# A change to a kernel

A Trainium2 kernel in Tile. Each change is traced through the code before it is run; then its result is given, and at the end why.

## The inputs

From the reference program:

~~~python
kernel_name = 'mk_prb_d1_jaxref_r2_1632b0'
~~~

The reference program's inputs, by name, type and shape:

~~~text
L0_attn_x: float32 [8, 1024, 512]
L0_attn_wq: float32 [512, 16, 32]
L0_attn_wk: float32 [512, 16, 32]
L0_attn_wv: float32 [512, 16, 32]
L0_attn_wo: float32 [512, 512]
L0_attn_omega: float32 [128, 32]
L0_attn_ln1_g: float32 [512]
L0_attn_ln1_b: float32 [512]
L0_attn_w1: float32 [512, 2048]
L0_attn_b1: float32 [2048]
L0_attn_w2: float32 [2048, 512]
L0_attn_b2: float32 [512]
L0_attn_ln2_g: float32 [512]
L0_attn_ln2_b: float32 [512]
L0_ffn_W_r: float32 [512, 512]
L0_ffn_W_k: float32 [512, 512]
L0_ffn_W_v: float32 [512, 512]
L0_ffn_mu_r: float32 [512]
L0_ffn_mu_k: float32 [512]
~~~

## The kernel

This version passes the check below.

~~~python
import heapq
import math
from contextlib import ExitStack
from itertools import islice
import concourse.bass as bass
import concourse.tile as tile
from concourse import mybir
from concourse._compat import with_exitstack
F32 = mybir.dt.float32
F16 = mybir.dt.float16
I32 = mybir.dt.int32
AF = mybir.ActivationFunctionType
ALU = mybir.AluOpType
AX = mybir.AxisListType
PSUM = bass.MemoryType.PSUM
DRAM = bass.MemoryType.DRAM
NB, S, D = 8, 1024, 512
H, HK, M = 16, 32, 128
FF = 2048
NG = 4
BLK = 512
XO = 16
NBK = NB * S // BLK
SX = 4.0
SW = 256.0
SV = 4.0
SU = 16.0
SG = 16.0
SKA = 4.0
KSC = 32.0 ** -0.25
EPSP = 0.375
LNA = math.log(EPSP / (1e-6 * 128.0 ** 0.5))
ZSUM = 2.0 ** 8
BF16 = mybir.dt.bfloat16
QLO = ['p', 'v', 'p', 'v']
BF16 = mybir.dt.bfloat16
NU = NB * 8
KPOOL = {"v", "skk", "e2", "ekh", "ekl", "kvp0", "kvp1", "kvp2", "kvp3", "kvb0", "kvb1", "kvb2", "kvb3",
         "xt", "nbL", "mvL", "mxk", "bik", "nsqk", "kvr", "kvz", "eps"}
CPOOL = {"xb", "mx4", "xs", "df", "xm", "kr", "rsg"}
QPOOL = {"xq", "skq", "eq", "pq", "nm", "rc", "ot", "oT", "mxq", "biq", "nsqq", "zq", "epq", "w1s"}
U2_BUFS = 6
WPOOL = {"v": 4, "q": 1}
LASTF = 10
CM0 = 6
TK = 72.55
TQ = 72.6
TC = 78.8
TM = 81.6
QT = (0.68, 0.77, 0.86, 0.95)
QDT = (0.27, 0.49)
QDF = (0.45, 0.75)
QF = (0.10, 0.30, 0.52, 0.90)
@with_exitstack
def block_kernel(ctx, tc, x, wq, wk, wv, wo, om3, ln1_g, ln1_b, w1, b1, w2, b2,
                 ln2_g, ln2_b, wr, wkk, wvv, mu_r, mu_k, out):
    nc = tc.nc
    dram = ctx.enter_context(tc.tile_pool(name="dram", bufs=1, space=DRAM))
    xn_d = [dram.tile([128, D], F32, name=f"xnd{i}") for i in range(NB * 8)]
    xt_d = [dram.tile([128, 2, 4, BLK], F16, name=f"xtd{i}") for i in range(NBK)]
    w1_d = [dram.tile([128, 2, 4, 128], F16, name=f"w1d{i}") for i in range(16)]
    w2_d = [dram.tile([128, 2, 512], F16, name=f"w2d{i}") for i in range(16)]
    z_d = [dram.tile([128, NG, 2, 4, 33], F16, name=f"zd{i}") for i in range(NB)]
    ep_d = [dram.tile([128, NG, 4, 33], F32, name=f"epd{i}") for i in range(NB)]
    ff_d = [dram.tile([128, D], F32, name=f"ffd{i}") for i in range(NB * 8)]
    pmm = ctx.enter_context(tc.tile_pool(name="pmm", bufs=2, space=PSUM))
    mem = {"n": 0}
    def mmt(shape, name):
        mem["n"] += 1
        if "px" in mem and mem["n"] % 3 == 0:
            return mem["px"].tile(shape, F32, name=name, tag="mm")
        return pmm.tile(shape, F32, name=name, tag="mm")
    wp = ctx.enter_context(tc.tile_pool(name="wA", bufs=1))
    sp = ctx.enter_context(tc.tile_pool(name="spA", bufs=2))
    low = ExitStack()
    early = ExitStack()
    proj = ExitStack()
    last = ExitStack()
    qctx = ExitStack()
    mctx = ExitStack()
    pools = {}
    P = {}
    pin = {"pe": None}
    def open_k():
        pools["wk"] = early.enter_context(tc.tile_pool(name="wK", bufs=1, side="right"))
        pools["k"] = early.enter_context(tc.tile_pool(name="spK", bufs=2, side="right"))
    def open_c():
        pools["wc"] = low.enter_context(tc.tile_pool(name="wC", bufs=1))
        pools["c"] = low.enter_context(tc.tile_pool(name="spC", bufs=2))
    def open_q():
        early.close()
        pools["wq"] = qctx.enter_context(tc.tile_pool(name="wQ", bufs=1, side="right"))
        pools["q"] = qctx.enter_context(tc.tile_pool(name="spQ", bufs=2, side="right"))
    def open_m():
        low.close()
        pools["wm"] = mctx.enter_context(tc.tile_pool(name="wM", bufs=1))
        pools["m"] = mctx.enter_context(tc.tile_pool(name="spM", bufs=2))
    def open_p():
        mem["px"] = proj.enter_context(tc.tile_pool(name="pmx", bufs=1, space=PSUM))
        pac = proj.enter_context(tc.tile_pool(name="pac", bufs=1, space=PSUM))
        ppj = proj.enter_context(tc.tile_pool(name="ppj", bufs=2, space=PSUM, side="right"))
        P["pj"] = (ppj, "pj", [128, 2, 4, 128])
        P["ac"] = (pac, "ac", [128, 512])
        mem["ac"] = pst("kac", "ac")
    def after(ins, name):
        tc.add_manual_dep(
            ins, name, mybir.DependencyInfo(mybir.DependencyClass.NoSync, mybir.DependencyReason.DATA),
            reason="issue order",
        )
    def chained(key, r):
        if key in pin:
            if pin[key]:
                after(r.ins, pin[key])
            pin[key] = r.ins.name
        return r
    def mm(*a, **k):
        return chained("pe", nc.tensor.matmul(*a, **k))
    def mm3(ps, stat, mov, sel_s, sel_m):
        n = 0
        for c in range(4):
            for a, w in ((0, 0), (0, 1), (1, 0)):
                mm(ps, sel_s(stat[a], c), sel_m(mov[w], c), start=(n == 0), stop=(n == 11))
                n += 1
    def tail_banks():
        for key in ("act", "dve", "gps", "spq"):
            pin[key] = None
        proj.close()
        del mem["px"]
        pS = last.enter_context(tc.tile_pool(name="pS", bufs=2, space=PSUM, reuse_waits="tile"))
        P["pj"] = (pS, "pS", [128, 1, 4, 128])
        P["ac"] = (pS, "pS", [128, 512])
        mem["acc"] = mctx.enter_context(
            tc.tile_pool(name="pacc", bufs=4, space=PSUM, side="right", reuse_waits="tile")
        )
    def end_banks():
        last.close()
        mem["pw"] = mctx.enter_context(tc.tile_pool(name="pw", bufs=2, space=PSUM, reuse_waits="tile"))
    def st(shape, dt, name, bufs=2, tag=None):
        tag = tag or name
        pool = pools["k"] if tag in KPOOL else pools["c"] if tag in CPOOL else pools["q"] if tag in QPOOL else sp
        return pool.tile(shape, dt, name=name, tag=tag, bufs=bufs)
    def sm_(shape, dt, name, bufs=2, tag=None):
        return pools["m"].tile(shape, dt, name=name, tag=tag or name, bufs=bufs)
    def pst(name, k):
        pool, tag, shape = P[k]
        return pool.tile(shape, F32, name=name, tag=tag)
    def pac_t(name, n, pat=None, at=None, **kw):
        t = pst(name, "ac")[:, 0:n] if at is None else mem["ac"][:, at:at + n]
        return t.rearrange(pat, **kw) if pat else t
    class Pinned:
        def __init__(self, eng, key):
            self.eng, self.key = eng, key
            pin[key] = None
        def __getattr__(self, nm):
            f = getattr(self.eng, nm)
            return lambda *a, **k: chained(self.key, f(*a, **k))
    dve, act, gps, spq = (
        Pinned(nc.vector, "dve"), Pinned(nc.scalar, "act"), Pinned(nc.gpsimd, "gps"), Pinned(nc.sync, "spq")
    )
    def us(t):
        return t / 15.4
    MM3 = 2.56
    def slot_pe(j):
        q = j + 8
        o = 2 if j % 4 in (1, 2) and 0 < j < 59 else 0
        f = j < 4 * NBK
        return [(0.0, MM3 * f), (2.56, MM3 * f), (5.12, MM3 * (j > 0)), (7.68, 0.6 * (q - 1 < NU)),
                (8.28, MM3 * (q + 1 < NU)), (10.84, MM3 * f), (13.4, 0.6 * (q - 1 < NU)), (14.0, MM3 * o),
                (16.56, MM3 * f), (19.12, 0.22 * (q < NU)), (19.34, MM3 * (j > 0)), (21.9, 0.22 * (q < NU)),
                (22.12, MM3 * f), (24.68, 0.22 * (q < NU)), (24.9, MM3 * f), (27.46, 0.22 * (q < NU))]
    warps = {}
    def warp(j, t):
        while t >= 27.68:
            j, t = j + 1, t - 27.68
        if j not in warps:
            r, tab = 0.0, []
            for a, d in slot_pe(j):
                d = max(d, 0.02)
                tab.append((a, r, d))
                r += d
            warps[j] = tab, r
        tab, ln = warps[j]
        a, r, d = [e for e in tab if e[0] <= t + 1e-6][-1]
        nx = min([e[0] for e in tab if e[0] > t + 1e-6], default=27.68)
        return TM + j + (r + (t - a) / (nx - a) * d) / ln
    def Y(j, t):
        return 0 if j is None else (warp(j, t),)
    def stats(pool, t, mv, tag, bufs=2):
        bst = pool.tile([128, 6], F32, name="bst" + tag, tag="bst" + tag, bufs=bufs)
        dve.bn_stats(bst, t)
        dve.bn_aggr(mv, bst)
    def rsqrt(pool, mv, eps, tag, scale=1.0, bufs=2):
        n = mv.shape[1]
        def sm(nm):
            return pool.tile([128, n], F32, name=nm + tag, tag=nm + tag, bufs=bufs)
        v = sm("va")
        dve.tensor_scalar(v, mv[:, :, 1], eps, None, ALU.add)
        y = sm("rs")
        yi = y.bitcast(I32)
        dve.tensor_scalar(yi, v.bitcast(I32), 1, None, ALU.logical_shift_right)
        dve.tensor_scalar(yi, yi, -1, 0x5F3759DF, ALU.mult, ALU.add)
        w = sm("nw")
        dve.tensor_tensor(w, v, y, ALU.mult)
        dve.tensor_tensor(w, w, y, ALU.mult)
        dve.scalar_tensor_tensor(w, w, -10.0 / 3.0, w, ALU.add, ALU.mult)
        dve.scalar_tensor_tensor(y, w, 5.0, y, ALU.add, ALU.mult)
        kap = -3.0 * scale / 16.0
        dve.scalar_tensor_tensor(w, v, kap * 9.0 / 64.0, y, ALU.mult, ALU.mult)
        dve.tensor_tensor(w, w, y, ALU.mult)
        dve.scalar_tensor_tensor(y, w, -3.0 * kap, y, ALU.add, ALU.mult)
        return y
    def ln_stats(pool, ts, eps, tag, scale=1.0, bufs=2):
        n = len(ts)
        mv = pool.tile([128, n, 2], F32, name="mv" + tag, tag="mv" + tag, bufs=bufs)
        for i, t in enumerate(ts):
            stats(pool, t, mv[:, i, :], tag, bufs)
        y = rsqrt(pool, mv, eps, tag, scale, bufs)
        return [(mv[:, i, 0:1], y[:, i:i + 1]) for i in range(n)]
    ones16 = wp.tile([128, 128], F16)
    gps.memset(ones16, 1.0)
    zmean = wp.tile([128, 128], BF16)
    gps.memset(zmean, 1.0 / ZSUM)
    epsc = wp.tile([128, 1], F32)
    gps.memset(epsc, EPSP)
    lnac = wp.tile([128, 1], F32)
    gps.memset(lnac, LNA)
    oms = wp.tile([96, 128], F16)
    mur = wp.tile([128, 4], F32)
    muk = wp.tile([128, 4], F32)
    def consts():
        o3 = sp.tile([96, 128], F32, tag="e", bufs=4, name="o3")
        spq.dma_start(out=o3, in_=om3)
        omf = sp.tile([96, 128], F16, tag="e", bufs=4, name="omf")
        act.activation(omf, o3, AF.Copy, scale=SU)
        oml = sp.tile([96, 128], F16, tag="e", bufs=4, name="oml")
        dve.scalar_tensor_tensor(oml, o3, SU, omf, ALU.mult, ALU.subtract)
        dve.tensor_copy(oms[0:64, :], omf[0:64, :])
        dve.tensor_copy(oms[64:96, :], oml[64:96, :])
        spq.dma_start(out=mur, in_=mu_r)
        spq.dma_start(out=muk, in_=mu_k)
    W = {}
    WSRC = {"v": wv, "k": wk, "q": wq, "fk": wkk, "fr": wr, "fv": wvv, "o": wo}
    def load_w(nm):
        pool = pools["wk"] if nm in "vk" else wp if nm == "q" else pools["wq"] if nm == "o" else pools["wc"]
        wh = pool.tile([128, 4, 512], F16, name="wh" + nm)
        wl = pool.tile([128, 4, 512], F16, name="wl" + nm)
        W[nm] = (wh, wl)
        n = 4 if nm == "v" else 2
        for c0 in range(0, 4, n):
            sts = []
            for c in range(c0, c0 + n):
                t = sp.tile([128, 512], F32, name="wst", tag="e", bufs=4)
                spq.dma_start(out=t, in_=WSRC[nm][c * 128:(c + 1) * 128, :])
                sts.append(t)
            yield 0.35
            for c, t in zip(range(c0, c0 + n), sts):
                act.activation(wh[:, c, :], t, AF.Copy, scale=SW)
                if nm in WPOOL and c < WPOOL[nm]:
                    act.activation(t, t, AF.Copy, scale=SW)
                    gps.tensor_tensor(wl[:, c, :], t, wh[:, c, :], ALU.subtract)
                else:
                    dve.scalar_tensor_tensor(wl[:, c, :], t, SW, wh[:, c, :], ALU.mult, ALU.subtract)
                yield 0.1
    xblk = {}
    xbt = {}
    xst = {}
    xts = {}
    xmv = {}
    vt = {}
    stk = {}
    kst = {}
    nrm = {}
    qst = {}
    kvp = {}
    kvz = {}
    ots = {}
    zq = {}
    xq = {}
    def Lx(i):
        xt = xts[i] = st([128, D], F32, "xt", 6)
        spq.dma_start(out=xt, in_=x[i * 128:(i + 1) * 128, :])
    def Ls(i):
        n, k = divmod(i, 4)
        if k == 0:
            xmv[n] = st([128, 4, 2], F32, "mvL", 2)
        stats(pools["k"], xts[i], xmv[n][:, k, :], "L")
    def Lr(n):
        mv = xmv[n]
        y = rsqrt(pools["k"], mv, 1e-5, "L", SX)
        nb = st([128, 4], F32, "nbL", 2)
        dve.scalar_tensor_tensor(nb, mv[:, :, 0], -1.0, y, ALU.mult, ALU.mult)
        xst[n] = (nb, y)
    def Ln(b, j):
        blk = j // 4
        i = b * 8 + j
        if j % 4 == 0:
            xb = st([128, 2, 4, XO + BLK], F16, "xb", 3)
            if blk == 0:
                gps.memset(xb[:, :, :, XO - 1:XO], 0.0)
            else:
                gps.tensor_copy(
                    xb[:, :, :, XO - 1:XO], xbt[b, blk - 1][:, :, :, XO + BLK - 1:XO + BLK]
                )
            xbt[b, blk] = xb
            xblk[b, blk] = (xb[:, 0], xb[:, 1])
        xb = xbt[b, blk]
        tt = slice((j % 4) * 128 + XO, (j % 4) * 128 + XO + 128)
        xt = xts.pop(i)
        nb, rs = xst[i // 4]
        act.activation(xt, xt, AF.Identity, bias=nb[:, i % 4:i % 4 + 1], scale=rs[:, i % 4:i % 4 + 1])
        yield us(0.65)
        hl = st([128, 2, D], F16, "u2", U2_BUFS)
        act.copy(hl[:, 0, :], xt)
        yield us(0.75)
        gps.tensor_tensor(hl[:, 1, :], xt, hl[:, 0, :], ALU.subtract)
        yield us(2.6)
        spq.dma_start(
            out=xb[:, :, :, tt], in_=hl.rearrange("p z (c k) -> p (z c) k", c=4), transpose=True
        )
        spq.dma_start(out=xn_d[i], in_=xt)
    def xstore(b, blk):
        spq.dma_start(out=xt_d[b * 2 + blk], in_=xbt[b, blk][:, :, :, XO:XO + BLK])
    def V(b, j):
        xp = xblk[b, j // 4]
        tt = slice((j % 4) * 128 + XO, (j % 4) * 128 + XO + 128)
        ps = mmt([128, 512], "psv")
        mm3(ps, xp, W["v"], lambda t, c: t[:, c, tt], lambda t, c: t[:, c, :])
        p3 = ps.rearrange("p (h k) -> p h k", h=H)
        sc = SV / (SX * SW)
        yield us(2.7)
        v = st([128, H, 65], F16, "v", 7)
        vt[b, j] = v
        gps.memset(v[:, :, 32:33], 1.0)
        act.activation(v[:, :, 0:32], p3, AF.Copy, scale=sc)
        yield us(2.3)
        dve.scalar_tensor_tensor(v[:, :, 33:65], p3, sc, v[:, :, 0:32], ALU.mult, ALU.subtract)
    def Lq(b, u):
        blk = u // NG
        xq[b, blk] = st([128, 2, 4, BLK], F16, "xq", 1)
        spq.dma_start(out=xq[b, blk], in_=xt_d[b * 2 + blk])
    def Lz(b):
        z = st([128, NG, 2, 4, 33], F16, "zq", 2)
        spq.dma_start(out=z, in_=z_d[b])
        ep = st([128, NG, 4, 33], F32, "epq", 2)
        spq.dma_start(out=ep, in_=ep_d[b])
        zq[b] = (z, ep)
    def proj_a(kind, b, u, j=None):
        blk, g = divmod(u, NG)
        ps = mmt([128, 512], "psu")
        gs = slice(g * 128, (g + 1) * 128)
        if kind == "k":
            mov, tsl = xblk[b, blk], slice(XO, XO + BLK)
        else:
            t = xq[b, blk]
            mov, tsl = (t[:, 0], t[:, 1]), slice(0, BLK)
        mm3(ps, W[kind], mov, lambda t, c: t[:, c, gs], lambda t, c: t[:, c, tsl])
        sc = KSC * SU / (SX * SW)
        yield us(2.65) if kind == "k" else Y(j, 10.9)
        u2 = st([128, 2, BLK], F16, "u2", U2_BUFS)
        act.activation(u2[:, 0, :], ps, AF.Copy, scale=sc)
        yield us(1.2) if kind == "k" else Y(j, 11.6)
        dve.scalar_tensor_tensor(u2[:, 1, :], ps, sc, u2[:, 0, :], ALU.mult, ALU.subtract)
        yield us(1.2) if kind == "k" else Y(j, 12.5)
        ud = dram.tile([128, 2, BLK], F16, name="ud", tag="ud" + kind, bufs=8)
        spq.dma_start(out=ud, in_=u2)
        stk[kind, b, u] = ud
        uT = st([128, 2, 4, 128], F16, "u2", U2_BUFS)
        spq.dma_start(out=uT, in_=u2.rearrange("p z (t k) -> p (z t) k", t=4), transpose=True)
        nrm[kind, b, u] = uT
    def norm(kind, b, u, j=None):
        uT = nrm[kind, b, u]
        uu = st([128, 4, 4, 32], F32, "e", 4)
        gps.tensor_tensor(uu.rearrange("p t h k -> p t (h k)"), uT[:, 0], uT[:, 1], ALU.add)
        uu = uu.rearrange("p t h k -> p (t h) k")
        yield us(4.0) if kind == "k" else Y(j, 27.68 + 7.2)
        act.activation(uu, uu, AF.Square, scale=1.0 / SU)
        yield us(5.0) if kind == "k" else Y(j, 27.68 + 9.6)
        sq = st([128, 16], F32, "sq")
        dve.tensor_reduce(sq, uu, AX.X, ALU.add)
        nsq = st([128, 16], F32, "nsq" + kind, 3)
        if kind == "k":
            yield us(1.2)
            act.activation(nsq, sq, AF.Identity, scale=-0.5, bias=lnac)
        else:
            dve.tensor_scalar(nsq, sq, -0.5, LNA, ALU.mult, ALU.add)
        nrm[kind, b, u] = nsq
    def proj_l(kind, b, u):
        ud = stk[kind, b, u]
        sk = st([96, 4, BLK], F16, "sk" + kind, 2)
        for r, z in ((0, 0), (32, 1), (64, 0)):
            spq.dma_start(
                out=sk[r:r + 32, :, :], in_=ud[:, z, :].rearrange("(j k) t -> k j t", j=4)
            )
        stk[kind, b, u] = sk
    def KB(b, u, p):
        sk, nsq = stk["k", b, u], nrm["k", b, u]
        e = st([128, 2, 4, 128], F32, "e2", 2)
        pj = pst("pj", "pj")
        for w in range(2):
            for h in range(4):
                mm(
                    pj[:, w, h, :], sk[:, h, (p * 2 + w) * 128:(p * 2 + w + 1) * 128], oms, start=True, stop=True
                )
        yield us(1.0)
        mx = st([128, 8], F32, "mxk", 4)
        dve.tensor_reduce(mx, pj.rearrange("p w h m -> p (w h) m"), AX.X, ALU.max)
        yield us(1.3)
        bi = st([128, 8], F32, "bik", 4)
        dve.scalar_tensor_tensor(bi, mx, -1.0 / (SU * SU), nsq[:, p * 8:p * 8 + 8], ALU.mult, ALU.add)
        yield us(1.5 if p == 0 else 4.4)
        for w in range(2):
            for h in range(4):
                act.activation(
                    e[:, w, h, :], pj[:, w, h, :], AF.Exp, bias=bi[:, w * 4 + h:w * 4 + h + 1],
                    scale=1.0 / (SU * SU),
                )
            yield us(1.45)
        eh = st([128, 2, 4, 128], F16, "ekh", 3)
        el = st([128, 2, 4, 128], F16, "ekl", 3)
        act.activation(eh, e, AF.Identity, bias=epsc)
        yield us(5.5)
        dve.scalar_tensor_tensor(el, e, EPSP, eh, ALU.add, ALU.subtract)
        kst[b, u, p] = (eh, el)
    def KC(b, u):
        blk, g = divmod(u, NG)
        ac = pac_t("ackv", 260, "p (h k) -> p h k", at=0, h=4)
        for t in range(4):
            eh, el = kst[b, u, t // 2]
            v = vt[b, blk * 4 + t]
            for h in range(4):
                hh = g * 4 + h
                mm(
                    ac[:, h, :], eh[:, t % 2, h, :], v[:, hh, :], start=(t == 0 and h == 0), stop=False,
                    skip_group_check=True,
                )
                mm(
                    ac[:, h, 0:33], el[:, t % 2, h, :], v[:, hh, 0:33], start=False,
                    stop=(t == 3 and h == 3), skip_group_check=True,
                )
        yield us(2.5)
        if blk == 0:
            kp = st([128, 4, 65], F32, f"kvp{g}", 1)
            dve.tensor_copy(kp, ac)
            kvp[b, g] = kp
        else:
            kt = kvp[b, g]
            dve.tensor_tensor(kt, kt, ac, ALU.add)
        if blk:
            zb = st([128, 4], BF16, f"kvb{g}", 1)
            dve.tensor_copy(zb, kt[:, :, 32:33].rearrange("p h o -> p (h o)"))
            yield us(0.9)
            gps.tensor_tensor(kt[:, :, 0:32], kt[:, :, 0:32], kt[:, :, 33:65], ALU.add)
            kvz[b, g] = (kt, zb)
    def KD(b, g):
        kt, zb = kvz[b, g]
        sm = pac_t("acs", 4, at=500)
        mm(sm, zmean, zb, start=True, stop=True)
        yield us(8.6)
        rz = st([128, 4], F32, "kvr", 2)
        dve.reciprocal(rz, sm)
        eng = gps if b < NB - 1 else dve
        if b < NB - 1:
            yield us(0.6)
        kn = kt[:, :, 0:33]
        eng.tensor_tensor(kn, kn, rz[:, :, None].to_broadcast([128, 4, 33]), ALU.mult)
        z = st([128, 2, 4, 33], F16, "kvz", 2)
        eng.tensor_copy(z[:, 0], kn)
        eng.tensor_tensor(z[:, 1], kn, z[:, 0], ALU.subtract)
        kvz[b, g] = z
    def KE(b, g):
        z = kvz[b, g]
        sm = pac_t("acs", 132, "p (h k) -> p h k", at=320, h=4)
        mm(sm, ones16, z[:, 0], start=True, stop=False)
        mm(sm, ones16, z[:, 1], start=False, stop=True)
        yield us(1.3)
        ep = st([128, 4, 33], F32, "eps", 2)
        act.activation(ep, sm, AF.Copy, scale=EPSP)
        yield us(2.5)
        spq.dma_start(out=z_d[b][:, g], in_=z)
        spq.dma_start(out=ep_d[b][:, g], in_=ep)
    mixd = {}
    kact = {}
    rr = {}
    def mix(bk, p, m0, m1):
        def to(share):
            return (m0 + share * (m1 - m0),)
        b, blk = divmod(bk, 2)
        hh, ll = xblk[b, blk]
        mixd.setdefault(bk, {})
        xm = {nm: st([128, 2, BLK], F32, "xm", 2) for nm in "kr"}
        o = XO - 1
        for w in range(2):
            c = p * 2 + w
            xs = st([128, BLK + 1], F32, "xs", 1)
            gps.tensor_tensor(xs, hh[:, c, o:o + BLK + 1], ll[:, c, o:o + BLK + 1], ALU.add)
            yield to(0.07 + 0.36 * w)
            df = st([128, BLK], F32, "df", 1)
            gps.tensor_tensor(df, xs[:, 1:BLK + 1], xs[:, 0:BLK], ALU.subtract)
            for nm, mu, f in (("k", muk, 0.21), ("r", mur, 0.28)):
                yield to(f + 0.36 * w)
                dve.scalar_tensor_tensor(
                    xm[nm][:, w], df, mu[:, c:c + 1], xs[:, 0:BLK], ALU.mult, ALU.add
                )
            yield to(0.36 + 0.36 * w)
        cs = slice(p * 2, p * 2 + 2)
        for nm, f in (("k", 0.81), ("r", 0.97)):
            if p == 0:
                mixd[bk][nm] = st([128, 2, 4, BLK], F16, "mx4", 4)
            m = mixd[bk][nm]
            act.copy(m[:, 0, cs, :], xm[nm])
            yield to(f)
            dve.tensor_tensor(m[:, 1, cs, :], xm[nm], m[:, 0, cs, :], ALU.subtract)
            yield to(f + 0.03)
    def ffn_k(bk, d):
        if d == 0:
            kact[bk] = st([128, 2, 4, BLK], F16, "kx4", 4, "mx4")
        k4 = kact[bk]
        m = mixd[bk]["k"]
        ps = mmt([128, BLK], "psk")
        ds = slice(d * 128, (d + 1) * 128)
        mm3(ps, W["fk"], (m[:, 0], m[:, 1]), lambda t, c: t[:, c, ds], lambda t, c: t[:, c, :])
        yield us(3.2)
        kr = st([128, BLK], F32, "kr", 2)
        act.activation(kr, ps, AF.Relu, scale=SKA ** 0.5 / (SX * SW))
        yield us(0.8)
        act.activation(kr, kr, AF.Square)
        yield us(0.8)
        act.copy(k4[:, 0, d, :], kr)
        yield us(0.8)
        gps.tensor_tensor(k4[:, 1, d, :], kr, k4[:, 0, d, :], ALU.subtract)
    def ffn_r(bk, t):
        m = mixd[bk]["r"]
        ps = mmt([128, 512], "psr")
        tt = slice(t * 128, (t + 1) * 128)
        mm3(ps, (m[:, 0], m[:, 1]), W["fr"], lambda a, c: a[:, c, tt], lambda a, c: a[:, c, :])
        yield us(3.2)
        r = st([128, 512], F32, "rsg", 2)
        act.activation(r, ps, AF.Tanh, scale=0.5 / (SX * SW))
        rr[bk, t] = r
    def ffn_o(bk, t):
        k4 = kact[bk]
        ps = mmt([128, 512], "psf")
        tt = slice(t * 128, (t + 1) * 128)
        mm3(ps, (k4[:, 0], k4[:, 1]), W["fv"], lambda a, c: a[:, c, tt], lambda a, c: a[:, c, :])
        yield us(3.2)
        r = rr[bk, t]
        dve.scalar_tensor_tensor(r, r, 1.0, ps, ALU.add, ALU.mult)
        yield us(4.2)
        spq.dma_start(out=ff_d[bk * 4 + t], in_=r)
    def QB(b, u, t, j=None):
        if t == 0:
            qst[b, u] = []
        p = (19.12, 21.9, 24.68, 27.46)[t]
        sk, nsq = stk["q", b, u], nrm["q", b, u]
        e = st([128, 4, 128], F32, "e", 4)
        pj = pst("pj", "pj")[:, 0]
        for h in range(4):
            mm(pj[:, h, :], sk[:, h, t * 128:(t + 1) * 128], oms, start=True, stop=True)
        yield Y(j, p + 0.3)
        mx = st([128, 4], F32, "mxq", 4)
        dve.tensor_reduce(mx, pj, AX.X, ALU.max)
        yield Y(j, p + 1.05)
        bi = st([128, 4], F32, "biq", 4)
        dve.scalar_tensor_tensor(bi, mx, -1.0 / (SU * SU), nsq[:, t * 4:t * 4 + 4], ALU.mult, ALU.add)
        yield Y(j, p + 1.3)
        for h in range(4):
            act.activation(e[:, h, :], pj[:, h, :], AF.Exp, bias=bi[:, h:h + 1], scale=1.0 / (SU * SU))
        eq = st([128, 2, 4, 128], F16, "eq", 3)
        act.copy(eq[:, 0], e)
        yield Y(j, p + (3.9 if t == 0 else 3.1))
        eng = dve if QLO[t] == "v" else gps
        eng.tensor_tensor(eq[:, 1], e, eq[:, 0], ALU.subtract)
        yield Y(j, p + (5.3 if t == 0 else 4.2))
        pq = st([128, 2, 4, 128], F16, "pq", 4)
        spq.dma_start(out=pq, in_=eq.rearrange("p z h m -> p (z h) m"), transpose=True)
        qst[b, u].append(pq)
    def QD(b, u, p, j=None):
        blk, g = divmod(u, NG)
        zt, et = zq[b]
        z, ep = zt[:, g], et[:, g]
        if p == 0:
            ots[b, u] = st([128, 4, 128], F32, "ot", 2)
        ot = ots[b, u]
        ac = pac_t("acn", 264, "p (w h k) -> p w h k", w=2, h=4)
        for w in range(2):
            pq = qst[b, u][p * 2 + w]
            for h in range(4):
                for a, c in ((0, 0), (0, 1), (1, 0)):
                    mm(
                        ac[:, w, h, :], pq[:, a, h, :], z[:, c, h, :], start=(a + c == 0), stop=(a == 1),
                        skip_group_check=True,
                    )
        yield Y(j, (8.4, 14.05)[p])
        nm = st([128, 2, 4, 33], F32, "nm", 2)
        dve.tensor_tensor(
            nm.rearrange("p w h k -> p w (h k)"),
            ac.rearrange("p w h k -> p w (h k)"),
            ep.rearrange("p h k -> p (h k)")[:, None, :].to_broadcast([128, 2, 132]),
            ALU.add,
        )
        rc = st([128, 8], F32, "rc", 3)
        dve.reciprocal(rc, nm[:, :, :, 32:33].rearrange("p w h o -> p (w h o)"))
        dve.tensor_tensor(
            ot[:, p * 2:p * 2 + 2, :].rearrange("p w (h k) -> p (w h) k", h=4),
            nm[:, :, :, 0:32].rearrange("p w h k -> p (w h) k"),
            rc[:, :, None].to_broadcast([128, 8, 32]),
            ALU.mult,
        )
    def QE(b, u, j=None):
        ot = ots[b, u]
        o2 = st([128, 2, 4, 128], F16, "u2", U2_BUFS)
        act.copy(o2[:, 0], ot)
        yield Y(j, 16.5)
        gps.tensor_tensor(o2[:, 1], ot, o2[:, 0], ALU.subtract)
        yield Y(j, 18.0)
        oT = st([128, 2, 4, 128], F16, "oT", 6)
        spq.dma_start(out=oT, in_=o2.rearrange("p z t k -> p (z t) k"), transpose=True)
        ots[b, u] = (oT[:, 0], oT[:, 1])
    x1T = {}
    x1s = {}
    gel = {}
    accs = {}
    w1t = {}
    cst = {}
    w2t = {}
    def bvec(src, name):
        t = pools["wm"].tile([128, D], F32, name=name, tag=name, bufs=1)
        spq.dma_start(out=t, in_=src[None, :].to_broadcast([128, D]))
        cst[name] = t
    def mlp_consts():
        bvec(ln1_g, "g1")
        bvec(ln1_b, "be1")
        b1t = cst["b1"] = pools["wm"].tile([128, 16], F32, name="b1t")
        spq.dma_start(out=b1t, in_=b1)
        bvec(b2, "bb2")
        w2t[0] = pools["wm"].tile([128, 16, 512], F16, name="w2h")
        w2t[1] = pools["wm"].tile([128, 16, 512], F16, name="w2l")
    def split_mlp(k):
        fc = k // 2
        stg = st([128, 512], F32, "e", 4)
        if k % 2 == 0:
            src = w1[:, fc * 128:(fc + 1) * 128].rearrange("(c p) k -> p c k", p=128)
            dst = w1_d[fc].rearrange("p z c k -> p z (c k)")
            spq.dma_start(out=stg.rearrange("p (c k) -> p c k", c=4), in_=src)
        else:
            dst = w2_d[fc]
            spq.dma_start(out=stg, in_=w2[fc * 128:(fc + 1) * 128, :])
        yield us(4.5)
        hl = st([128, 2, 512], F16, "u2", U2_BUFS)
        act.activation(hl[:, 0], stg, AF.Copy, scale=SW)
        yield us(0.8)
        act.activation(stg, stg, AF.Copy, scale=SW)
        yield us(0.8)
        gps.tensor_tensor(hl[:, 1], stg, hl[:, 0], ALU.subtract)
        yield us(4.0)
        spq.dma_start(out=dst, in_=hl)
    def get_w1(n, fc):
        t = w1t[n, fc] = st([128, 2, 4, 128], F16, "w1s", 4)
        spq.dma_start(out=t, in_=w1_d[fc])
    def load_w2(fc):
        for z in range(2):
            spq.dma_start(out=w2t[z][:, fc, :], in_=w2_d[fc][:, z])
    XSC = SV * SW
    xns = {}
    def Ln2(i):
        xns[i] = sm_([128, D], F32, "xn", 2)
        spq.dma_start(out=xns[i], in_=xn_d[i])
    def O(n, t, tev=None):
        b, blk = divmod(n, 2)
        i = n * 4 + t
        xn = xns.pop(i)
        ps = mmt([128, 512], "pso")
        o4 = [[ots[b, blk * 4 + c][z] for c in range(4)] for z in range(2)]
        mm3(ps, o4, W["o"], lambda a, c: a[c][:, t, :], lambda t, c: t[:, c, :])
        yield 0 if tev is None else (tev,)
        x1 = sm_([128, D], F32, "x1", 11)
        dve.scalar_tensor_tensor(x1, xn, XSC / SX, ps, ALU.mult, ALU.add)
        x1s.setdefault(n, []).append(x1)
    def bstat(key, n, t):
        k = t % 2 if key == "P" else t
        if k == 0:
            xmv[key, n] = pools["m"].tile(
                [128, 2 if key == "P" else 4, 2], F32, name="mv" + key, tag="mv" + key, bufs=2
            )
        stats(pools["m"], x1s[n][t] if key == "P" else fins[n, t], xmv[key, n][:, k, :], key)
    def rstat(key, n, t0):
        mv = xmv[key, n]
        y = rsqrt(pools["m"], mv, 1e-6 * (XSC * XSC if key == "P" else 1.0), key, bufs=2)
        for k in range(mv.shape[1]):
            ms[key, n, t0 + k] = (mv[:, k, 0:1], y[:, k:k + 1])
    ms = {}
    def pre(n, t, ts=None):
        def at_(k):
            return 0 if ts is None else (ts[k],)
        if t == 0:
            x1T[n] = sm_([128, 2, 4, BLK], F16, "x1b", 2)
        tt = slice(t * 128, (t + 1) * 128)
        x1 = x1s[n][t]
        mean, rs = ms["P", n, t]
        dve.scalar_tensor_tensor(x1, x1, mean, cst["g1"], ALU.subtract, ALU.mult)
        yield at_(0)
        dve.scalar_tensor_tensor(x1, x1, rs, cst["be1"], ALU.mult, ALU.add)
        yield at_(1)
        hl = st([128, 2, D], F16, "u2", U2_BUFS)
        act.activation(hl[:, 0, :], x1, AF.Copy, scale=SX)
        yield at_(2)
        dve.scalar_tensor_tensor(hl[:, 1, :], x1, SX, hl[:, 0, :], ALU.mult, ALU.subtract)
        yield at_(3)
        spq.dma_start(
            out=x1T[n][:, :, :, tt], in_=hl.rearrange("p z (c k) -> p (z c) k", c=4), transpose=True
        )
        gps.tensor_tensor(x1, x1, cst["bb2"], ALU.add)
    def mlp1(n, fc):
        j, k = 4 * n + fc // 4, fc % 4
        if "pw" in mem and fc % 2:
            ps = mem["pw"].tile([128, BLK], F32, name="psw1", tag="w1")
        else:
            ps = mmt([128, BLK], "psw0")
        w, xt = w1t[n, fc], x1T[n]
        mm3(ps, (w[:, 0], w[:, 1]), (xt[:, 0], xt[:, 1]), lambda a, c: a[:, c, :], lambda a, c: a[:, c, :])
        yield Y(j, (2.7, 5.3, 13.5, 19.2)[k])
        g = sm_([128, BLK], F32, "g", 2)
        act.activation(g, ps, AF.Gelu, scale=1.0 / (SX * SW), bias=cst["b1"][:, fc:fc + 1])
        yield Y(j, (4.2, 6.0, 15.2, 23.2)[k])
        if n == NBK - 1 and fc >= LASTF:
            gg = st([128, 2, BLK], F16, "gg", 6, "oT")
        else:
            gg = sm_([128, 2, BLK], F16, "gg", 5)
        dve.tensor_scalar(gg[:, 0], g, SG, None, ALU.mult)
        dve.scalar_tensor_tensor(gg[:, 1], g, SG, gg[:, 0], ALU.mult, ALU.subtract)
        gel[n, fc] = gg
    def mlp2(n, fc, ts=range(4)):
        gg = gel[n, fc]
        for t in ts:
            if fc == 0:
                accs[n, t] = mem["acc"].tile([128, 512], F32, name="acc", tag="acc")
            a = accs[n, t]
            tt = slice(t * 128, (t + 1) * 128)
            mm(a, gg[:, 0, tt], w2t[0][:, fc, :], start=(fc == 0), stop=False)
            mm(a, gg[:, 0, tt], w2t[1][:, fc, :], start=False, stop=False)
            mm(a, gg[:, 1, tt], w2t[0][:, fc, :], start=False, stop=(fc == 15))
    fins = {}
    def fin_a(n, t):
        y = x1s[n][t]
        dve.scalar_tensor_tensor(y, accs[n, t], 1.0 / (SG * SW), y, ALU.mult, ALU.add)
        fins[n, t] = y
    def fin_s(n, t):
        (ms["F", n, t],) = ln_stats(pools["m"], [fins[n, t]], 1e-6, "G", bufs=2)
    def fin_b(n, t, ts):
        y = fins[n, t]
        i = n * 4 + t
        f = sm_([128, 512], F32, "xf", 3)
        spq.dma_start(out=f, in_=ff_d[i])
        xi = sm_([128, 512], F32, "xf", 3)
        spq.dma_start(out=xi, in_=x[i * 128:(i + 1) * 128, :])
        yield (ts[0],)
        gps.tensor_tensor(xi, xi, cst["be2"], ALU.add)
        yield (ts[1],)
        dve.scalar_tensor_tensor(xi, f, 0.5 / (SKA * SW), xi, ALU.mult, ALU.add)
        yield (ts[2],)
        mean, rs = ms["F", n, t]
        dve.scalar_tensor_tensor(y, y, mean, cst["g2"], ALU.subtract, ALU.mult)
        yield (ts[3],)
        dve.scalar_tensor_tensor(y, y, rs, xi, ALU.mult, ALU.add)
        yield (ts[4],)
        spq.dma_start(out=out[i * 128:(i + 1) * 128, :], in_=y)
    ev = []
    def at(tau, f, *a):
        ev.append((tau, len(ev), f, a))
    def unpin():
        for key in ("act", "dve", "gps", "spq"):
            pin.pop(key, None)
    def final(n):
        bvec(ln2_g, "g2")
        bvec(ln2_b, "be2")
    open_k()
    open_c()
    open_p()
    at(-8.0, load_w, "v")
    at(-3.2, load_w, "k")
    at(-3.6, consts)
    for nm, tau in (("fk", 1.6), ("fr", 3.2), ("fv", 4.8)):
        at(tau, load_w, nm)
    for i in range(NU):
        b, u = divmod(i, 8)
        at(i - 5 + us(0.5) if i > 5 else -9, Lx, i)
        at(i - 4 + us(4.9) if i > 3 else -7, Ls, i)
        if u % 4 == 0:
            at(i - 1 + us(7.3) if i else -6, Lr, i // 4)
        at(i + us(5.6) if i > 3 else -5 + 0.1 * i, Ln, b, u)
        if u % 4 == 3:
            at(i + 1.5, xstore, b, u // 4)
        at(i + 3 + us(9.45), V, b, u)
        at(i + 4 + us(2.56), proj_a, "k", b, u)
        at(i + 4 + us(10.6), proj_l, "k", b, u)
        at(i + 4 + us(12.6), norm, "k", b, u)
        at(i + 5 + us(9.0), KB, b, u, 0)
        at(i + 5 + us(14.56), KB, b, u, 1)
        at(i + 7 + us(7.7), KC, b, u)
        if u >= 4:
            at(i + 8 + us(2.53), KD, b, u - 4)
            at(i + 9 + us(7.65 if b < NB - 1 else 2.6), KE, b, u - 4)
    GR = [("k", 0), ("k", 1), ("k", 2), ("k", 3), ("r", 0), ("r", 1), ("o", 0), ("o", 1), ("r", 2),
          ("r", 3), ("o", 2), ("o", 3)]
    spots = [c + us(o) for c in range(CM0, CM0 + 72) for o in (0.0, 5.12, 12.0)]
    spots = [t for k, t in enumerate(spots) if k % 9 != 8]
    for bk in range(NBK):
        for k, (nm, a) in enumerate(GR):
            tau = spots[bk * 12 + k]
            if k == 0:
                m0 = max(4 * bk + 3.95, tau - 4.5)
                m1 = max((m0 + tau - 0.3) / 2, tau - 2.4)
                at(m0, mix, bk, 0, m0, m1)
                at(m1, mix, bk, 1, m1, tau - 0.3)
            at(tau, {"k": ffn_k, "r": ffn_r, "o": ffn_o}[nm], bk, a)
    for k in range(32):
        at(12.3 + 1.5 * k, split_mlp, k)
    at(TK, unpin)
    at(TK, open_q)
    at(TQ - 4.95, load_w, "q")
    at(TQ + 2.05, load_w, "o")
    for i in range(NU):
        b, u = divmod(i, 8)
        s, j = TQ + i, i - 9
        if j < 0:
            e = 0.45 if i else 0
            if u % NG == 0:
                at(s + 0.30 - e, Lq, b, u)
            at(s + 0.31 - e, proj_a, "q", b, u)
            at(s + 0.32 - e, proj_l, "q", b, u)
            at(s + 0.96 - e, norm, "q", b, u)
        else:
            if u % NG == 0:
                at(warp(j - 1, 11.0) if j else s - 0.4, Lq, b, u)
            at(warp(j, 8.28), proj_a, "q", b, u, j)
            at(warp(j, 15.6), proj_l, "q", b, u)
            at(warp(j, 18.0), norm, "q", b, u, j)
        if u == 0:
            at(s + 1.05, Lz, b)
        for t in range(4):
            if j + 1 < 0:
                at(s + 1 + QF[t], QB, b, u, t)
            else:
                at(warp(j + 1, (19.12, 21.9, 24.68, 27.46)[t]), QB, b, u, t, j + 1)
        for p in range(2):
            if j + 2 < 0:
                at(s + 2 + QDF[p], QD, b, u, p)
            else:
                at(warp(j + 2, (7.68, 13.4)[p]), QD, b, u, p, j + 2)
        if j + 2 < 0:
            at(s + 2.80, QE, b, u)
        else:
            at(warp(j + 2, 15.4), QE, b, u, j + 2)
    at(TC, open_m)
    at(TC, mlp_consts)
    at(TM - 0.05, tail_banks)
    at(warp(4 * NBK - 5, 0.0) - 0.001, end_banks)
    at(warp(3, 0.0), final, 0)
    for n in range(NBK):
        for t in range(4):
            if n == 0:
                tau = TQ + 6.5 + 0.3 * (t // 2) + 0.01 * (t % 2)
                at(tau - 0.001, Ln2, t)
                at(tau, O, n, t)
                at(TQ + 7.2 + 0.02 * t, bstat, "P", n, t)
                if t % 2:
                    at(TQ + 7.21 + 0.02 * t, rstat, "P", n, t - 1)
                at(TQ + 7.3 + 0.15 * t, pre, n, t)
            else:
                j = 4 * n - 3 + t // 2
                w = t % 2
                at(warp(j, 6.0 + 0.3 * w), Ln2, n * 4 + t)
                at(warp(j, 14.0 + 1.28 * w), O, n, t, warp(j, 15.33 + 1.26 * w))
        j = 4 * n
        if n:
            at(warp(j - 3, 16.0), bstat, "P", n, 0)
            at(warp(j - 3, 17.4), bstat, "P", n, 1)
            at(warp(j - 2, 7.2), rstat, "P", n, 0)
            at(warp(j - 2, 10.4), pre, n, 0, [warp(j - 2, t) for t in (12.4, 14.3, 15.7, 17.5)])
            at(warp(j - 2, 13.1), pre, n, 1, [warp(j - 2, t) for t in (15.9, 16.8, 18.3, 19.3)])
            at(warp(j - 2, 17.6), bstat, "P", n, 2)
            at(warp(j - 2, 20.4), bstat, "P", n, 3)
            at(warp(j - 1, 1.2), rstat, "P", n, 2)
            at(warp(j - 1, 3.4), pre, n, 2, [warp(j - 1, t) for t in (7.0, 7.1, 12.7, 13.3)])
            at(warp(j - 1, 10.4), pre, n, 3, [warp(j - 1, t) for t in (12.1, 12.2, 16.4, 17.6)])
        for fc in range(16):
            s = j + fc // 4
            k = fc % 4
            tau = warp(s, (0.0, 2.56, 10.84, 16.56)[k])
            if n == 0:
                at(tau - 1.0 if fc > 3 else TM - 5.0 + fc, get_w1, n, fc)
                at(tau - 0.8, load_w2, fc)
            else:
                at(warp(s - 1, (2.9, 5.4, 13.8, 19.4)[k]), get_w1, n, fc)
            at(tau, mlp1, n, fc)
            if n == NBK - 1 and fc >= LASTF:
                continue
            at(warp(s, 22.12) if k == 0 else warp(s, 24.9) if k == 1 else warp(s + 1, (5.12, 19.34)[k - 2]),
               mlp2, n, fc)
        if n < NBK - 1:
            for t in range(4):
                at(warp(j + 4, 20.2 + 0.65 * t), fin_a, n, t)
                at(warp(j + 5, (1.3, 7.2, 10.5, 12.7)[t]), bstat, "F", n, t)
            at(warp(j + 5, 20.4), rstat, "F", n, 0)
            for t, c in enumerate((
                (18.0, 24.6, 26.6, 28.9, 29.7, 30.6),
                (30.0, 43.0, 48.2, 49.0, 55.36 + 24.4, 55.36 + 25.5),
                (10.0, 18.0, 20.4, 26.0, 26.7, 28.0),
                (25.6, 27.7, 28.9, 34.9, 38.1, 39.2),
            )):
                w = [min(warp(j + (5, 5, 7, 7)[t], v), TM + 4 * NBK - 0.01 + 0.001 * k) for k, v in enumerate(c)]
                at(w[0], fin_b, n, t, w[1:])
        else:
            for t in range(4):
                e = TM + 4 * n + 4.0 + 0.1 * t
                for fc in range(LASTF, 16):
                    at(e, mlp2, n, fc, (t,))
                at(e, fin_a, n, t)
                at(e, fin_s, n, t)
                at(e, fin_b, n, t, (e,) * 5)
    todo = [(tau, k, f, a) for tau, k, f, a in ev]
    heapq.heapify(todo)
    seq = len(ev)
    while todo:
        tau, k, f, a = heapq.heappop(todo)
        g = f(*a) if callable(f) else f
        if g is not None:
            d = next(g, None)
            if d is not None:
                heapq.heappush(todo, (d[0] if isinstance(d, tuple) else tau + d, seq, g, ()))
                seq += 1
    last.close()
    mctx.close()
    qctx.close()
_INS = [
    "x", "wq", "wk", "wv", "wo", "om3", "ln1_g", "ln1_b", "w1", "b1", "w2", "b2",
    "ln2_g", "ln2_b", "wr", "wkk", "wvv", "mu_r", "mu_k",
]
def kernel(**inputs):
    import numpy as np
    import concourse.bacc as bacc
    from concourse.bass_utils import run_bass_kernel_spmd
    a = {k: np.asarray(v) for k, v in inputs.items()}
    A = lambda n: a["L0_attn_" + n]
    Fn = lambda n: a["L0_ffn_" + n]
    data = {
        "x": A("x").reshape(NB * S, D),
        "wq": A("wq").reshape(D, D),
        "wk": A("wk").reshape(D, D),
        "wv": A("wv").reshape(D, D),
        "wo": A("wo"),
        "om3": np.concatenate([A("omega").T] * 3, axis=0),
        "ln1_g": A("ln1_g"),
        "ln1_b": A("ln1_b"),
        "w1": A("w1"),
        "b1": A("b1").reshape(16, 128).T,
        "w2": A("w2"),
        "b2": A("b2"),
        "ln2_g": A("ln2_g"),
        "ln2_b": A("ln2_b"),
        "wr": Fn("W_r").T,
        "wkk": Fn("W_k").T,
        "wvv": Fn("W_v").T,
        "mu_r": Fn("mu_r").reshape(4, 128).T,
        "mu_k": Fn("mu_k").reshape(4, 128).T,
    }
    nc = bacc.Bacc("TRN2", target_bir_lowering=False, num_devices=1)
    arrays, args = {}, []
    for name in _INS:
        v = np.ascontiguousarray(data[name])
        arrays[f"in_{name}"] = v
        args.append(
            nc.dram_tensor(f"in_{name}", v.shape, mybir.dt.from_np(v.dtype), kind="ExternalInput").ap()
        )
    args.append(nc.dram_tensor("out_0", (NB * S, D), F32, kind="ExternalOutput").ap())
    with tile.TileContext(nc, schedule_with_timeline_sim=True) as tc:
        block_kernel(tc, *args)
    r = run_bass_kernel_spmd(nc, [arrays], core_ids=[0])
    return r.results[0]["out_0"].reshape(NB, S, D)
~~~

## The check

Each version is built for the chip and then run in the instruction-level simulator with its race detector on. The run must end, and the outputs must be finite and agree with the reference within bounds. A version can fail by a data race, a semaphore race, a deadlock, NaN or inf, wrong values, a read of memory that it has not written, or a refusal by the build. The simulator fills memory that was never written with NaN and refuses most reads of bytes that still belong to an earlier tile. Tile gives a tile its slot at its first write; tiles of one tag take their slots in the order in which the code first writes them, while other ready work may be reordered; a deadlock over slots is found when the kernel is built.

## Change 1, to the kernel above

~~~diff
--- before.py
+++ after.py
@@ -802,16 +802,21 @@
             at(i + 9 + us(7.65 if b < NB - 1 else 2.6), KE, b, u - 4)
     GR = [("k", 0), ("k", 1), ("k", 2), ("k", 3), ("r", 0), ("r", 1), ("o", 0), ("o", 1), ("r", 2),
           ("r", 3), ("o", 2), ("o", 3)]
-    spots = [c + us(o) for c in range(CM0, CM0 + 72) for o in (0.0, 5.12, 12.0)]
-    spots = [t for k, t in enumerate(spots) if k % 9 != 8]
+    wide = [TQ + c + o for c in range(6) for o in (0.0, 0.15, 0.35, 0.5, 0.65, 0.8)]
+    wide = [t for t in wide if t < TC - 0.6]
+    spots = [c + us(o) for c in range(CM0, 62) for o in (0.0, 5.12, 12.0)]
+    spots = [spots[k * len(spots) // 144] for k in range(144)]
+    n = 48 - len(wide) - 5
+    spots += [c + us(12.0) for c in range(62, 67)] + [67 + 5.5 * k / n for k in range(n)] + wide
     for bk in range(NBK):
         for k, (nm, a) in enumerate(GR):
             tau = spots[bk * 12 + k]
             if k == 0:
-                m0 = max(4 * bk + 3.95, tau - 4.5)
-                m1 = max((m0 + tau - 0.3) / 2, tau - 2.4)
+                end = {12: 61.3, 14: 74.0}.get(bk, tau)
+                m0 = max(4 * bk + 3.95, end - {14: 2.8, 15: 2.1}.get(bk, 4.5))
+                m1 = max((m0 + end - 0.3) / 2, end - 2.4)
                 at(m0, mix, bk, 0, m0, m1)
-                at(m1, mix, bk, 1, m1, tau - 0.3)
+                at(m1, mix, bk, 1, m1, end - 0.3)
             at(tau, {"k": ffn_k, "r": ffn_r, "o": ffn_o}[nm], bk, a)
     for k in range(32):
         at(12.3 + 1.5 * k, split_mlp, k)
~~~

### Trace

1. Diff, in order.
   - `wide` and the two `spots` lines: new emission times for the 192 FFN groups `ffn_k`, `ffn_r`, `ffn_o`. Touched tags: `mm`, `kr`, `mx4`, `rsg`.
   - `n = 48 - len(wide) - 5` and the concatenation: the count of fill spots.
   - `end`, `m0`, `m1`: new times for `mix`. Touched: `xb` reads, `xs`, `df`, `xm`, first writes in `mx4`.
   - No shape, pool size or instruction is altered.

2. Does `spots` hold 192 entries? `wide` keeps times below 78.2. c=0..4 gives 30; c=5 keeps 77.6, 77.75, 77.95, 78.1. That is 34, so n = 9. The first part has 56·3 = 168 spots, thinned to 144 with top index 143·168//144 = 166. 144+5+9+34 = 192, and the last index is 15·12+11 = 191. The list ascends: ..., 61.33, 62.78..66.78, 67.0..71.89, 72.6..78.1. The name `n` is rebound by `for n in range(NBK)` before its next use, and nested functions use their own `n`.

3. Start times per block (index 12·bk): bk 0 6.0, bk 1 10.78, bk 8 43.33, bk 9 48.0, bk 10 52.78, bk 11 57.33, bk 12 62.78, bk 13 71.28, bk 14 74.25, bk 15 76.25. `mix` ends 0.3 before `end`; for bk 12 and 14, `end` (61.3, 74.0) is earlier than the FFN start, so each mix is emitted before its readers.

4. Is `xb` (3 slots) overwritten before `mix` reads it? Block bk+3 first writes at 4(bk+3)+0.36 through pinned `gps`, so a later `mix` read would form a cycle. The last `xs` read is at m1 + 0.36·(share span).
   - bk 1: m0 = 7.95, m1 = 9.21, last read about 9.7, against 16.36.
   - bk 10: m0 = 48.28, m1 = 50.38, last read 51.14, against 52.36.
   - bk 11: m1 = 54.93, last read 55.69, against 56.36.
   - bk 12: m0 = 56.8, m1 = 58.9, last read 59.66, against 60.36. The 61.3 override is what keeps this one early.
   - bk 13 to 15: no block 16 exists.
   
   The lower bound `4 * bk + 3.95` stays after the last `Ln` transpose, emitted near 4·bk+3.62.

5. Does `mx4` (4 slots) cycle? First-write order is K, R (mix), X (`kx4`). R of bk+1 needs K of bk released, after `ffn_k(bk, 3)`. K is first written at share 0.72 of p=0, R at 0.84.
   - bk 0 to 1: `ffn_k(0, 3)` at 7.0, R1 at 9.01.
   - bk 11 to 12: index 135 maps to 157, time 58.33; R12 at 58.56. K12's predecessor X10 was freed after 56.78.
   - bk 12 to 13: k3 at 65.78, R13 at 68.54.
   - bk 13 to 14: m0 = 71.2, m1 = 72.45, K14 at 72.10, R14 at 72.25. `ffn_k(13, 3)` is spot 159 = 72.75. R14 is emitted before K13's last reader. Live at that point: K13, R13, X13 (first written 71.59), K14. This place needs following.
   - bk 14 to 15: k3 at 74.75, R15 at 74.91.

6. Can the R14 `act.copy` and K13's reader block each other? The copy waits for K13's release, which needs PE groups k2 (72.6) and k3 (72.75). PE is pinned, so everything before k3 matters.
   - The PE work before them is KE(7,3) at 72.17, whose inputs come from KD's `dve` work near 71.7, ahead of R14.
   - k2 and k3 need `mm` banks. The earlier users are `ffn_o(12, 3)` (read near 70.88), k0 and k1; k1's Relu is emitted at 72.10, Square at 72.15 and copy at 72.20, all before 72.25 in the pinned `act` chain.
   - `W["fk"]` and K13 itself are complete.
   
   So k2 and k3 need nothing behind R14.

7. What stands behind R14? On `act`, KE's `ep` activation at 72.253; on `dve`, R14's low part at 72.41; on `spq`, KE's stores at 72.42. At `TK` = 72.55 `unpin` drops those chains, so k2's evacuations are not chained. `open_q` reuses K-pool space, so `xq` may wait for KE's stores and thus for k3; but the consumer `proj_a("q", 0, 0)` is emitted at 72.91, after k3 at 72.75. PE can therefore run k2 and k3, K13 is freed, and R14 follows. The result is a stall. Mix p=1 of bk 14 waits through `xm` and `xs`, but no PE work up to k3 uses it.

8. Do dense spots emit a read before its write? Smallest three-spot gap in `wide` is 0.45. `ffn_k` emits its low half at +(3.2+2.4)/15.4 = 0.364; `ffn_o(bk, 0)` is three spots after k3, so the write precedes it (bk 13: 73.11 against 73.25). `rr` is set 0.208 after `ffn_r`; `ffn_o` reads it 0.208 after its own later spot, so the key exists.

9. `rsg` has two slots: r2's tanh is at its spot +0.208; o0's store is at its spot +0.481. Two spots are at least 0.3 apart, so tanh is emitted at o0+0.508 or later. For bk 13: store 73.73, tanh 73.81. `kr`: two spots plus 0.208 is 0.508, after the release at 0.364.

10. `mm` banks with six groups per unit: a group may be emitted before the evacuation of the one before it. After 72.55 `act` and `dve` are unchained, and each evacuation needs only slots freed by earlier PE groups or by other engines. The PE stalls at most. The Trainium skill's PSUM page makes two engines on one bank × quadrant an error; every `mm` tile goes through the pool, whose release waits order matmul and reader. Within 62 to 71.9 the density is lower than before.

11. Does any FFN emission outlive the C pools? The last `ffn_o` is at 78.1, its final store at 78.1+0.208+0.273 = 78.58, before `at(TC, open_m)` at 78.8 calls `low.close()`. `ff_d` is read by `fin_b` only after `TM`. Mix of bk 15: m0 = 74.15, m1 = 75.05, end 75.95. Mixes of bk 11 and bk 12 overlap from 56.8 to 57.03, but bk 12's first `xm` write is at 57.24, after bk 11's last read at 56.97.

12. Weighing. The arithmetic per group is the same, so values do not move. The riskiest access is R14's first write, emitted half a unit before K13's last reader; it closes because k1's evacuations precede it and `at(TK, unpin)` frees what follows. If that reading is wrong, the failure would be a slot deadlock at build. The forecast is a pass.

Verdict before the run: it passes the check (chance of passing: 80 in 100).

### Result

The version passed the check.

## Why change 1 passed

A near version deadlocked:

~~~text
DeadlockException: Deadlock detected!
Tile xs_13626 (needed by I-13627, InstTensorTensor from kernel.py::156) is waiting for a slot of tag 'xs' (without tag= or offset=, a tile's tag is its name) of pool 'spC' (bufs=1); all of that tag's slots are held by xs_13621.
If the tiles on a line above must be live at the same time, raise bufs= for their tag or give some of them another tag.
  line 982, in kernel: with tile.TileContext(nc, schedule_with_timeline_sim=True) as tc:
~~~

From that version to this one:

~~~diff
--- before.py
+++ after.py
@@ -493,5 +493,4 @@
             c = p * 2 + w
             xs = st([128, BLK + 1], F32, "xs", 1)
-            print("XS", bk, p, w, str(xs)[:90])
             gps.tensor_tensor(xs, hh[:, c, o:o + BLK + 1], ll[:, c, o:o + BLK + 1], ALU.add)
             yield to(0.07 + 0.36 * w)
@@ -815,5 +814,5 @@
             if k == 0:
                 end = {12: 61.3, 14: 74.0}.get(bk, tau)
-                m0 = max(4 * bk + 3.95, end - (2.1 if bk == 15 else 4.5))
+                m0 = max(4 * bk + 3.95, end - {14: 2.8, 15: 2.1}.get(bk, 4.5))
                 m1 = max((m0 + end - 0.3) / 2, end - 2.4)
                 at(m0, mix, bk, 0, m0, m1)
~~~

The tightest place is tag `xs`, one slot. In `mix`, one `gps.tensor_tensor` fills it, and the subtraction into `df` then reads it on the same pinned `gps` queue, later in issue order. Two interleaved `mix` generators can therefore lock.

Block 13 starts its FFN at 71.28, so its second half runs from 68.88 to 70.98 and first writes its second `xs` at 69.634. In the near version block 14 had m0 = 74.0 - 4.5 = 69.5. Its `xs` is written at 69.5 and not read for `df` until 69.647. Block 13's next `xs` write lies between them on `gps`: it needs the slot, while a read that must end before the slot is freed stands behind it. The message fits: `xs_13626` waits and `xs_13621` holds the only slot. It names no blocks, but only block 14's mix times differ between the two versions, and only block 13's mix overlaps block 14's 69.5 to 73.7.

`{14: 2.8, 15: 2.1}.get(bk, 4.5)` moves m0 to 71.2, after 70.98. Block 14's mix ends at 73.7, before block 15's 74.15. Blocks 11 and 12 do overlap, from 56.8 to 57.03, but block 11's last `xs` read is at 56.28.

The rule comes from the message (one buffer, all slots held) and from the `chained` order in the code.

On a chip. No chip run of this version is shown, and a pass in the simulator leaves that open.

The trace in hindsight. The forecast was right. Its decisive steps, 5 to 7, closed the `mx4` wait, but the place that broke in the near version was never tested: no step compares block 14's m0 = 71.2 with block 13's end at 70.98 for one-slot `xs`. Step 11 checks only blocks 11 and 12, and only `xm`.

Step 4 is false in "The last `xs` read is at m1 + 0.36": that is the last `xb` read, which writes `xs`; the last `xs` read is at share 0.64, for block 11 at 56.28, not 55.69. Its `xb` conclusion stands.

The pass settles step 6: R14's copy at 72.25 ahead of `ffn_k(13, 3)` at 72.75 does not deadlock. Steps 7 and 10 leaned on assumed readiness of unchained work.

To carry over. When a change moves emission times of generators that share a one-slot tag on a pinned queue, compare each one's start with the previous one's end, and place every first write and read of that tag in issue order.
